# A change to a kernel

A Trainium2 kernel in raw Bass. Each change is traced through the code before it is run; then its result is given, and at the end why.

## The inputs

From the reference program:

~~~python
kernel_name = 'mk_adaln_d1_jaxref_r8_61d2ea'
~~~

The reference program's inputs, by name, type and shape:

~~~text
L0_attn_x: float32 [4, 512, 128]
L0_attn_Wd_q_w: float32 [128, 64]
L0_attn_Wd_q_b: float32 [64]
L0_attn_Wu_q_w: float32 [64, 128]
L0_attn_Wu_q_b: float32 [128]
L0_attn_Wq_r_w: float32 [64, 128]
L0_attn_Wq_r_b: float32 [128]
L0_attn_Wk_r_w: float32 [128, 128]
L0_attn_Wk_r_b: float32 [128]
L0_attn_Wd_kv_w: float32 [128, 64]
L0_attn_Wd_kv_b: float32 [64]
L0_attn_Wu_k_w: float32 [64, 128]
L0_attn_Wu_k_b: float32 [128]
L0_attn_Wu_v_w: float32 [64, 128]
L0_attn_Wu_v_b: float32 [128]
L0_attn_Wo_w: float32 [128, 128]
L0_attn_Wo_b: float32 [128]
L0_ffn_Wg: float32 [128, 8]
L0_ffn_W1: float32 [8, 128, 512]
L0_ffn_b1: float32 [8, 512]
L0_ffn_W2: float32 [8, 512, 128]
L0_ffn_b2: float32 [8, 128]
L0_c: float32 [4, 128]
L0_wmod: float32 [128, 768]
~~~

## The kernel

This version passes the check below. Parts that the changes do not touch are left out, as marked.

~~~python
import numpy as np
import concourse.bass as bass
from concourse import mybir
from contextlib import ExitStack
NB, L, D = 4, 512, 128
NT = NB * L
NH, HD = 16, 8
DC = 64
TC = L // 128
NS = NB * NH // 4
NE, FF, CAP = 8, 512, 2
TOP = NT * CAP // NE
FC = FF // 128
SC = TOP // 128
SCALE = 1.0 / 12.0
EPS = 1e-5
PART_Q = [0, 0, 0, 1, 1, 2]
PART_K = [1, 0, 2, 0, 1, 0]
PR = 8 * len(PART_Q)
HW = D + NE + D
ROUNDS = 15
EXACT = 10
EXP_BANKS = [(4, 5)[n] if n < 2 else (4, 5, 7)[(n + 1) % 3] for n in range(2 * 2 * TC)]
TURN_BANKS, LAST_TURN = (0, 2), 7
CHUNKS, SLOT_BANK = ((0, 2), (2, NE)), (2, 6)
M_GA, M_SB, M_CB, M_GB = range(4)
def build(nc, t, out):
    fp32, bf16, fp16, i32 = mybir.dt.float32, mybir.dt.bfloat16, mybir.dt.float16, mybir.dt.int32
    ACT = mybir.ActivationFunctionType
    ALU = mybir.AluOpType
    AX = mybir.AxisListType
    ds = bass.ds
    qs_dram = nc.dram_tensor("q_parts", [NB, len(PART_Q), 2, HD, 8, L], bf16, kind="Internal").ap()
    ks_dram = nc.dram_tensor("k_parts", [NB, len(PART_Q), 2, HD, 8, L], bf16, kind="Internal").ap()
    rows_dram = nc.dram_tensor("rows", [NT, HW], fp32, kind="Internal").ap()
    ctx = ExitStack()
    with ctx:
        def sb(name, shape, dt=fp32):
            return ctx.enter_context(nc.sbuf_tensor(name, shape, dt))
        def sem(name):
            return ctx.enter_context(nc.semaphore(name))
        X = sb("X", [128, NB * TC, D])
        cT = sb("cT", [D, NB])
        wmod = sb("wmod", [D, 6 * D])
        w_x = sb("w_x", [D, 3 * D])
        w_ct = sb("w_ct", [128, 5 * D])
# ... lines 47 to 53 left out
        wg_wide = sb("wg_wide", [D, 15 + 128])
        ident = sb("ident", [128, 128])
        se = sb("se", [D, 4, NB])
        modcol = sb("modcol", [D, 4, NB])
# ... lines 58 to 66 left out
        MQ, EK, MK, EQ = (sb(n, [128, 2, 2, L], bf16) for n in ("MQ", "EK", "MK", "EQ"))
# ... lines 68 to 71 left out
        PT = big[:, :].rearrange("p (u j c q) -> p u j c q", u=2, j=4, c=TC)
        VA = sb("VA", [128, 2, TC, 4, 32])
# ... lines 74 to 76 left out
        def carve():
            at = [0]
            def view(*shape, dt=fp32):
                n = int(np.prod(shape)) * (4 if dt in (fp32, i32) else 2) // 4
                v = big[:, at[0]:at[0] + n]
                at[0] += n
                assert at[0] <= 2 * 4 * TC * L
                v = v if dt == fp32 else v.bitcast(dt)
                names = "abcd"[:len(shape)]
                return v.rearrange(f"p ({' '.join(names)}) -> p {' '.join(names)}", **dict(zip(names, shape)))
            return view
# ... lines 88 to 93 left out
        def flat(buf, letters):
            axes = " ".join(letters)
            return buf[:].rearrange(f"p {axes} -> p ({axes})")
# ... lines 97 to 108 left out
        NSEG = 128 // NE
        NSEG_ACT = 13
# ... lines 111 to 129 left out
        tok32, warm = sb("tok32", [128, NSEG]), sb("warm", [128, 1])
        ones = sb("ones", [128, 128])
        ps = ctx.enter_context(nc.psum_tensor("ps", [128, 8, 512], fp32))
        l_x = [sem(f"l_x{b}") for b in range(NB)]
# ... lines 134 to 167 left out
        s_next, s_reach, s_found = sem("s_next"), sem("s_reach"), sem("s_found")
        s_one_ab, s_slot, s_idx, s_ones = sem("s_one_ab"), sem("s_slot"), sem("s_idx"), sem("s_ones")
        l_w1 = [sem(f"l_w1_{u}") for u in range(2)]
        l_w2 = [sem(f"l_w2_{u}") for u in range(2)]
# ... lines 172 to 176 left out
        def max_bank(u, n):
            return 2 * ((u + n + (n >= TC)) % 2)
        @block.sync
        def _(sp):
            sp.dma_start(cT[:], t["cT"]).then_inc(l_c, 16)
            sp.dma_start(wmod[:], t["wmod"]).then_inc(l_c, 16)
            sp.dma_start(ident[:], t["ident"]).then_inc(l_id, 16)
            for b in range(NB):
                sp.dma_start(X[:, b * TC:(b + 1) * TC, :],
# ... lines 186 to 199 left out
            def store_parts(b, u):
                for buf, dram, order, done, w in ((kp, ks_dram, PART_K, s_kl, w_k),
                                                  (qp, qs_dram, PART_Q, s_ql, w_q)):
                    sp.wait_ge(done, b + 1)
                    places = dram[b].rearrange("j a d h t -> (a d h) j t")
                    for p in range(3):
                        at = [j for j in range(len(order)) if order[j] == p]
                        step = at[1] - at[0] if len(at) > 1 else 1
                        sp.dma_start(
                            places[:, at[0]:at[-1] + 1:step, :],
                            buf[:, u, p, :].unsqueeze(1).to_broadcast([128, len(at), L])).then_inc(w[u], 16)
            def load_group(s, kbuf, qbuf, slot, done):
                for buf, part in ((kbuf, ks_dram), (qbuf, qs_dram)):
                    for half in range(2):
                        if isinstance(s, int):
                            src = part[s // 4:s // 4 + 1, :, half, :, 2 * (s % 4):2 * (s % 4) + 2, :]
                        else:
                            src = part[ds(s // 4, 1), :, half, :, ds((s % 4) * 2, 2), :]
                        rows = slice(64 * half, 64 * half + PR)
                        sp.dma_start(buf[rows, slot], src.rearrange("o j d i t -> (o j) d (i t)")).then_inc(done, 16)
            def load_max(s, slot):
                sp.wait_ge(s_parts, s + 1)
                for half in range(2):
                    for p in range(3):
                        r = 64 * half + PR + p
                        sp.dma_start(EQ[r:r + 1, slot].rearrange("p i q -> p (i q)"),
                                     mxp[8 * half:8 * half + 8, slot, p, :]).then_inc(l_e[slot], 16)
            def step(s, u, more_max=True, more=True):
                if more_max:
                    sp.wait_ge(s_mx, 8 * (s + 2))
                    load_group(s + 3, MK, MQ, 1 - u, l_m[1 - u])
                if more:
                    if not (isinstance(s, int) and s == 0):
                        sp.wait_ge(s_sc, 16 * s)
                    load_group(s + 1, EK, EQ, 1 - u, l_e[1 - u])
                    load_max(s + 1, 1 - u)
# ... lines 236 to 248 left out
            for u in range(2):
                sp.wait_ge(w_k[u], 16 + 96)
                sp.wait_ge(w_q[u], 16 + 96)
            step(0, 0)
            step(1, 1)
            with sp.Fori(1, NS // 2 - 2) as it:
                step(it * 2, 0)
                step(it * 2 + 1, 1)
            step(12, 0)
            step(13, 1, more_max=False)
            step(14, 0, more_max=False)
            sp.wait_ge(s_gate, 2)
            for b in range(NB):
# ... lines 262 to 271 left out
            def load_expert(e, u):
                if isinstance(e, int):
                    a, b = t["w1"][e], t["w2"][e]
                else:
                    a = t["w1"][ds(e, 1)].rearrange("o h f -> (o h) f")
                    b = t["w2"][ds(e, 1)].rearrange("o f h -> (o f) h")
                    sp.wait_ge(s_up, (e - 1) * FC)
                sp.dma_start(w1s[:, u, :], a).then_inc(l_w1[u], 16)
                if not isinstance(e, int):
                    sp.wait_ge(s_dn, (e - 1) * 2)
                sp.dma_start(w2s[:, u, :, :], b.rearrange("(c p) h -> p c h", p=128)).then_inc(l_w2[u], 16)
# ... lines 283 to 288 left out
        def _(pool):
# ... lines 290 to 302 left out
            nc.gpsimd.memset(VA[:, :, :, :, HD:HD + 1], 1.0).then_inc(s_prep, 1)
            nc.gpsimd.memset(ones[:], 1.0).then_inc(s_ones, 1)
            nc.gpsimd.memset(wg_wide[:], 0.0).then_inc(s_prep, 1)
            pool.wait_ge(s_prep, 3)
# ... lines 307 to 309 left out
            def rotate_q(b):
                pool.wait_ge(s_qt, b + 2)
                nc.gpsimd.tensor_tensor(qad[:], qcs[:], qss[:], ALU.add).then_inc(s_qad, 1)
            def parts_q(b, u, more=True):
                pool.wait_ge(s_qad, b + 2)
                pool.wait_ge(s_u, b + 2)
                nc.gpsimd.tensor_tensor(qf[:], qad[:], qu[:], ALU.add).then_inc(s_qf, 1)
                pool.wait_ge(s_qf, b + 2)
                pool.wait_ge(s_qh, b + 1)
                nc.gpsimd.tensor_tensor(qr[:], qf[:], qp[:, u, 0, :], ALU.subtract).then_inc(s_qr, 1)
                if more:
                    rotate_q(b + 1)
                pool.wait_ge(s_qm, b + 1)
                nc.gpsimd.tensor_tensor(qp[:, u, 2, :], qr[:], qp[:, u, 1, :], ALU.subtract).then_inc(s_ql, 1)
# ... lines 324 to 327 left out
            parts_q(NB - 2, 0)
            parts_q(NB - 1, 1, more=False)
            pool.wait_ge(s_prep, 2)
            def values(s, u):
                if not (isinstance(s, int) and s < 2):
                    pool.wait_ge(s_pv, s - 1)
                pool.sem_inc(s_held, 1)
                src = (Vall[:, s // 4, s % 4] if isinstance(s, int)
                       else Vall[:, ds(s // 4, 1), ds(s % 4, 1)].rearrange("p a b c d -> p (a b c) d"))
                nc.gpsimd.tensor_copy(VA[:, u, :, :, 0:HD],
                                      src.rearrange("p c (j d) -> p c j d", d=HD)).then_inc(s_va, 1)
# ... lines 339 to 368 left out
            def rstd_2(b):
                t4 = slice(b * TC, (b + 1) * TC)
                pool.wait_ge(s_v2, b + 1)
                nc.gpsimd.tensor_tensor(rstd2[:, t4], var2[:, t4], mhalf[:, 0:TC], ALU.pow).then_inc(s_r2, 1)
            def rows_2(b):
                pool.wait_ge(s_xn2, b + 1)
                rows = rw[:, b * TC:(b + 1) * TC, 0:D]
                scale, shift = (modrow[:, b:b + 1, m * D:(m + 1) * D].to_broadcast([128, TC, D]) for m in (M_CB, M_SB))
                nc.gpsimd.tensor_tensor(rows, xn2[:, b % 2], scale, ALU.mult).then_inc(s_xm2, 1)
                pool.wait_ge(s_xm2, b + 1)
                nc.gpsimd.tensor_tensor(rows, rows, shift, ALU.add).then_inc(s_h2, 1)
# ... lines 380 to 389 left out
            def gather(e, tiles=range(SC)):
                if e >= 2 and tiles[0] == 0:
                    pool.wait_ge(s_gg, e - 1)
                for c in tiles:
                    pool.indirect_dma_start(
                        out=ex[:, e % 2, c, :], out_offset=None, in_=rows_dram,
                        in_offset=bass.IndirectOffsetOnAxis(ap=idx[:, e, c:c + 1], axis=0)).then_inc(g_in[e % 2], 16)
            def scatter(e):
                if e > 0:
                    pool.wait_ge(w_sc[(e - 1) % 2], (e - 1) // 2 * 64 + 64)
                for c in range(SC):
                    if c % (SC // 2) == 0:
                        pool.wait_ge(s_yo, 2 * e + c // (SC // 2) + 1)
                    pool.indirect_dma_start(
                        out=out_rows, out_offset=bass.IndirectOffsetOnAxis(ap=idx[:, e, c:c + 1], axis=0),
                        in_=ys[:, e % 2, c, :], in_offset=None, compute_op=ALU.add).then_inc(w_sc[e % 2], 16)
# ... lines 406 to 422 left out
        def _(act):
            act.wait_ge(l_c, 32)
            nc.scalar.activation(se[:, 0, :], cT[:], ACT.Exp, scale=-1.0).then_inc(s_silu, 1)
            def modrow_out(b):
                act.wait_ge(s_mod, b + 2)
                nc.scalar.activation(modrow[:, b, :], ps[:, 2 + b % 2, :], ACT.Copy).then_inc(s_modr, 1)
# ... lines 429 to 431 left out
            def h_out(b):
                act.wait_ge(s_T, b + 1)
                nc.scalar.activation(hT[:, b, :], ps[:, 6 + b % 2, :], ACT.Identity,
                                     bias=modcol[:, 0, b:b + 1], scale=modcol[:, 1, b:b + 1]).then_inc(s_hT, 1)
            def ct_out(b):
                act.wait_ge(s_CT, b + 1)
                nc.scalar.activation(ct[:, b, :], ps[:, b % 2, :], ACT.Identity, bias=bcol[:, 0:1]).then_inc(s_ct, 1)
# ... lines 439 to 462 left out
            def max_out(s):
                act.wait_ge(s_mt, s + 1)
                if not (isinstance(s, int) and s == 0):
                    act.wait_ge(s_parts, s)
                nc.scalar.activation(mxn[:], ps[0:16, 7, 0:128], ACT.Copy).then_inc(s_mn, 1)
            def out_copy(s):
                act.wait_ge(s_pv, s + 1)
                if not (isinstance(s, int) and s == 0):
                    act.wait_ge(s_ot, s)
                nc.scalar.activation(osb[:], ps[:, 6, :], ACT.Copy).then_inc(s_oe, 1)
            def gates_out(b):
                act.wait_ge(s_gl, b + 1)
                cols = slice(b * TC * NE, (b + 1) * TC * NE)
                nc.scalar.activation(ge[:, cols], ps[:, 1, cols], ACT.Exp, scale=-1.0).then_inc(s_ge, 1)
            def step(s, u, prev=True, more_max=True, last=False, banks=EXP_BANKS):
                for n in range(16):
                    if n == 0 and prev:
                        out_copy(s - 2)
                    if n == 2 and more_max:
                        max_out(s + 1)
                    if n == 9 and last:
                        out_copy(14)
                    if n in (7, 13) and last:
                        gates_out(n // 8)
                    i, kc, half = n // 8, (n // 2) % 4, n % 2
                    if n == 0 and not (isinstance(s, int) and s < 2):
                        act.wait_ge(s_pv, s - 1)
                    act.wait_ge(s_sc, 16 * s + n + 1)
                    nc.scalar.activation(PT[:, u, 2 * i + half, kc, :], ps[:, banks[n], :], ACT.Exp,
                                         scale=SCALE).then_inc(s_ex, 1)
            max_out(0)
            max_out(1)
            step(0, 0, prev=False, more_max=False)
            step(1, 1, prev=False)
            with act.Fori(1, NS // 2 - 1) as it:
                step(it * 2, 0)
                step(it * 2 + 1, 1)
            step(14, 0, banks=(4, 5) * 8)
            step(15, 1, more_max=False, last=True, banks=(4, 5) * 8)
            out_copy(15)
            gates_out(2)
# ... lines 504 to 507 left out
            nc.scalar.activation(tok32[:], tok16[:], ACT.Copy).then_inc(s_tok, 1)
            act.wait_ge(s_ones, 1)
            nc.scalar.activation(warm[:], ones[:, 0:1], ACT.Gelu)
            for n, (first, last) in enumerate(CHUNKS):
                if n == 1:
# ... lines 513 to 522 left out
            def gelu(e, u):
                if not (isinstance(e, int) and e < 2):
                    act.wait_ge(s_dn, (e - 1) * 2)
                for f in range(FC):
                    act.wait_ge(s_up, e * FC + f + 1)
                    bias = b1c[:, e, f:f + 1] if isinstance(e, int) else b1c[:, ds(e, 1), f]
                    nc.scalar.activation(hid[:, u, f, :], ps[:, 1 + f, :], ACT.Gelu, bias=bias).then_inc(s_gelu, 1)
# ... lines 530 to 535 left out
        def _(dve):
# ... lines 537 to 542 left out
            def moments(b):
                t4 = slice(b * TC, (b + 1) * TC)
                dve.wait_ge(l_x[b], 16)
                for n in range(b * TC, (b + 1) * TC):
                    ins = nc.vector.bn_stats(stat[:, n, :], X[:, n, :])
                ins.then_inc(s_stat, 1)
                dve.wait_ge(s_stat, 2 * b + 1)
                for n in range(b * TC, (b + 1) * TC):
                    ins = nc.vector.bn_aggr(mv[:, n, :], stat[:, n, :])
                ins.then_inc(s_stat, 1)
                dve.wait_ge(s_stat, 2 * b + 2)
                nc.vector.tensor_scalar_add(var[:, t4], mv[:, t4, 1], EPS).then_inc(s_ln, 1)
            def norm(b):
                dve.wait_ge(s_rstd, b + 1)
                for n in range(b * TC, (b + 1) * TC):
                    ins = nc.vector.tensor_scalar(xn[:, n, :], X[:, n, :], mv[:, n, 0:1], rstd[:, n:n + 1],
                                                  ALU.subtract, ALU.mult)
                ins.then_inc(s_xn, 1)
# ... lines 561 to 588 left out
            def values_out(b):
                dve.wait_ge(s_V, b + 1)
                nc.vector.tensor_tensor(
                    Vall[:, b], ps[:, 4 + b % 2, :].rearrange("p (c g d) -> p g c d", c=TC, g=4),
                    bv_row[:].rearrange("p (g d) -> p g d", g=4).unsqueeze(2).to_broadcast([128, 4, TC, 32]),
                    ALU.add).then_inc(s_vd, 1)
# ... lines 595 to 600 left out
            def rotate_k(b):
                dve.wait_ge(s_kAB, b + 1)
                nc.vector.scalar_tensor_tensor(out=kcs[:], in0=ps[:, 2, :], scalar=bcol[:, 5:6], in1=cos_t[:],
                                               op0=ALU.add, op1=ALU.mult)
                nc.vector.scalar_tensor_tensor(out=kss[:], in0=ps[:, 3, :], scalar=bcol[:, 6:7], in1=sin_t[:],
                                               op0=ALU.add, op1=ALU.mult).then_inc(s_kt, 1)
            def parts_k(b, u, more=True):
                dve.wait_ge(s_kt, b + 2)
                nc.vector.tensor_tensor(kad[:], kcs[:], kss[:], ALU.add).then_inc(s_kad, 1)
# ... lines 610 to 630 left out
            def normed(s, bank):
                dve.wait_ge(s_ot, s + 1)
                o = ps[:, bank, :].rearrange("p (a d) -> p a d", d=32)
                nc.vector.reciprocal(rs[:].unsqueeze(2), o[:, :, HD:HD + 1]).then_inc(s_rs, 1)
                dve.wait_ge(s_rs, s + 1)
                dst = (An[:, s // 4, :, s % 4, :] if isinstance(s, int) else
                       An[:, ds(s // 4, 1), :, ds(s % 4, 1), :].rearrange("p a q g c -> p (a q g) c"))
                nc.vector.tensor_tensor(
                    dst.rearrange("p q (j d) -> p q j d", d=HD),
                    o.rearrange("p (q j) d -> p q j d", j=4)[:, :, :, 0:HD],
                    rs[:].rearrange("p (q j) -> p q j", j=4).unsqueeze(3).to_broadcast([128, TC, 4, HD]),
                    ALU.mult).then_inc(s_no, 1)
            def maxima(s, u, n):
                if n == 0 and not (isinstance(s, int) and s < 2):
                    dve.wait_ge(s_mt, s - 1)
                dve.wait_ge(s_mx, 8 * s + n + 1)
                nc.vector.tensor_reduce(mx[:, u, :].rearrange("p (h a) -> p h a", h=2)[:, :, n],
                                        ps[:, max_bank(u, n):max_bank(u, n) + 2, :], AX.X, ALU.max,
                                        negate=True).then_inc(s_mxd, 1)
            def step(s, u, prev=True, more_max=True):
                for n in range(8):
                    if n == TC and prev:
                        normed(s - 2, TURN_BANKS[u])
                    if more_max:
                        maxima(s + 2, u, n)
# ... lines 656 to 671 left out
            def normed_2(b):
                dve.wait_ge(s_r2, b + 1)
                if b >= 2:
                    dve.wait_ge(s_xm2, b - 1)
                    dve.wait_ge(s_h2t, b - 1)
                for c in range(TC):
                    n = b * TC + c
                    ins = nc.vector.tensor_scalar(xn2[:, b % 2, c, :], x2[:, n, :], mv2[:, n, 0:1], rstd2[:, n:n + 1],
                                                  ALU.subtract, ALU.mult)
                ins.then_inc(s_xn2, 1)
            def a_out(b):
                dve.wait_ge(s_aT, b + 1)
                if b >= 2:
                    dve.wait_ge(s_y, b - 1)
                nc.vector.tensor_copy(aT[:, b % 2, :], ps[:, 0, :]).then_inc(s_aTe, 1)
            def h2_out(b):
                dve.wait_ge(s_h2t, b + 1)
                if b >= 2:
                    dve.wait_ge(s_gl, b - 1)
                nc.vector.tensor_scalar(h2T[:, b % 2, :], ps[:, 2, :], modcol[:, 3, b:b + 1], modcol[:, 2, b:b + 1],
                                        ALU.mult, ALU.add).then_inc(s_h2e, 1)
            def gates_in(b):
                cols = slice(b * TC * NE, (b + 1) * TC * NE)
                dve.wait_ge(s_ge, b + 1)
                nc.vector.tensor_scalar_add(ge[:, cols], ge[:, cols], 1.0).then_inc(s_g1, 1)
                dve.wait_ge(s_g1, b + 1)
                nc.vector.reciprocal(rw[:, b * TC:(b + 1) * TC, D:D + NE],
                                     ge[:, cols].rearrange("p (n e) -> p n e", e=NE)).then_inc(s_g, 1)
# ... lines 700 to 703 left out
            parts_k(NB - 2, 0)
            parts_k(NB - 1, 1, more=False)
            for n in range(3, 8):
                maxima(0, 0, n)
            for n in range(8):
                maxima(1, 1, n)
            step(0, 0, prev=False)
            step(1, 1, prev=False)
            with dve.Fori(1, NS // 2 - 1) as it:
                step(it * 2, 0)
                step(it * 2 + 1, 1)
            dve.wait_ge(s_xb, 1)
            a_out(0)
# ... lines 717 to 742 left out
            def counts(now):
                for j in range(3):
                    ins = nc.vector.tensor_scalar(ge3[:, j, :], sv, now[:, j:j + 1].bitcast(fp32), None, ALU.is_ge,
                                                  ALU.add, accum_out=cnt3[:, j:j + 1])
                ins.then_inc(s_cnt, 1)
            def reach(k):
                dve.wait_ge(s_tot, k + 1)
                nc.vector.tensor_scalar(reach3, ps[:, 0, 0:3], float(TOP), None, ALU.is_ge, ALU.add,
                                        accum_out=reached).then_inc(s_reach, 1)
                dve.wait_ge(s_reach, k + 1)
# ... lines 753 to 779 left out
            def link(ins):
                step_[0] += 1
                ins.then_inc(s_tk, 1)
                dve.wait_ge(s_tk, step_[0])
            link(nc.vector.tensor_scalar(gt, sv, base.bitcast(fp32), None, ALU.is_gt, ALU.add, accum_out=cnt_gt))
            link(nc.vector.tensor_scalar(eq, sv, base.bitcast(fp32), None, ALU.is_equal))
            dve.wait_ge(s_ones, 1)
            nc.vector.tensor_tensor_scan(ep, ones[:], eq, 0.0, ALU.mult, ALU.add).then_inc(s_sel, 1)
            dve.wait_ge(s_selp, 1)
            link(nc.vector.tensor_scalar(lim1, ps[:, 0, 0:1], -1.0, float(TOP), ALU.mult, ALU.add))
            link(nc.vector.tensor_tensor(lim, lim1, ps[:, 0, 1:2], ALU.subtract))
            link(nc.vector.scalar_tensor_tensor(out=junk, in0=ep, scalar=lim, in1=eq, op0=ALU.is_le, op1=ALU.mult))
            link(nc.vector.tensor_tensor(sel, junk, gt, ALU.add))
            nc.vector.tensor_tensor_scan(pp, ones[:], sel, 0.0, ALU.mult, ALU.add).then_inc(s_sel, 1)
            dve.wait_ge(s_selp, 2)
            nc.vector.scalar_tensor_tensor(out=junk, in0=pp, scalar=ps[:, 0, 2:3], in1=sel, op0=ALU.add,
# ... lines 796 to 802 left out
            def rows_up(e, u):
                dve.wait_ge(s_gt, e + 1)
                nc.vector.tensor_copy(exT[:, u, :], ps[:, 0, :]).then_inc(s_gx, 1)
            def factors(e, u):
                if not (isinstance(e, int) and e < 2):
                    dve.wait_ge(s_yo, (e - 1) * 2)
                g = ex[:, u, :, D + e:D + e + 1] if isinstance(e, int) else ex[:, u, :, ds(e + D, 1)]
                nc.vector.tensor_tensor(gg[:, u], ex[:, u, :, D + NE:HW], g.to_broadcast([128, SC, D]),
                                        ALU.mult).then_inc(s_gg, 1)
# ... lines 812 to 826 left out
                    rest = a_n.rearrange("p (e s) a -> p e s a", s=NSEG)[:, :, NSEG_ACT:NSEG, :]
                    nc.vector.tensor_tensor(rest, rest, tok16[:, NSEG_ACT:NSEG].unsqueeze(1).unsqueeze(3).to_broadcast(
                        [128, last - first, NSEG - NSEG_ACT, 16]), ALU.mult)
                nc.vector.tensor_tensor(one_b[:, t16, :], posb_h[:, t16].unsqueeze(2).to_broadcast([128, width, 32]),
                                        iota32[:].unsqueeze(1).to_broadcast([128, width, 32]),
                                        ALU.is_equal).then_inc(s_one_ab, 1)
                if n == 1:
                    rows_up(0, 0)
                dve.wait_ge(s_slot, 3 * n + 3)
                for w in range(4):
                    nc.vector.tensor_copy(
                        idx[32 * w:32 * w + 32, first:last, :],
                        ps[0:32, SLOT_BANK[n] + 1, first * 16:last * 16].rearrange(
                            "p (e c w) -> p e c w", c=4, w=4)[:, :, :, w]).then_inc(s_idx, 1)
            def gated(e, u):
                b2v = b2r[:, e:e + 1, :] if isinstance(e, int) else b2r[:, ds(e, 1), :]
                for h in range(2):
                    tiles = slice(h * SC // 2, (h + 1) * SC // 2)
                    dve.wait_ge(s_dn, e * 2 + h + 1)
                    nc.vector.tensor_tensor(yb[:, u, tiles], ps[:, 5 + h, 0:TOP // 2].rearrange("p (c d) -> p c d", d=D),
                                            b2v.to_broadcast([128, SC // 2, D]), ALU.add).then_inc(s_yb, 1)
                    if h == 0:
                        dve.wait_ge(s_gg, e + 1)
                        if not (isinstance(e, int) and e < 2):
                            dve.wait_ge(w_sc[u], (e // 2) * 64)
                    dve.wait_ge(s_yb, e * 2 + h + 1)
                    nc.vector.tensor_tensor(ys[:, u, tiles], yb[:, u, tiles], gg[:, u, tiles],
                                            ALU.mult).then_inc(s_yo, 1)
            factors(0, 0)
            rows_up(1, 1)
            factors(1, 1)
            gated(0, 0)
            with dve.Fori(0, NE // 2 - 1) as it:
                for u in (1, 0):
                    e = it * 2 + 2 - u
                    rows_up(e + 1, 1 - u)
                    factors(e + 1, 1 - u)
                    gated(e, u)
            gated(NE - 1, 1)
        @block.tensor
        def _(pe):
            mm = nc.tensor.matmul
            pe.wait_ge(s_silu, 4)
            for j, m in enumerate((0, 1, 3, 4)):
                ins = mm(ps[:, 4, j * NB:(j + 1) * NB], wmod[:, m * D:(m + 1) * D], se[:, 3, :], start=True, stop=True)
            ins.then_inc(s_mod, 1)
            def modrows(b):
                if b >= 2:
                    pe.wait_ge(s_modr, b - 1)
                mm(ps[:, 2 + b % 2, :], se[:, 3, b:b + 1].to_broadcast([D, 128]), wmod[:, 2 * D:6 * D],
                   start=True, stop=True).then_inc(s_mod, 1)
            modrows(0)
            modrows(1)
            pe.wait_ge(l_id, 16)
            pe.wait_ge(s_modc, 2)
            for n in range(NB + 2):
                if n < NB:
                    b = n
                    pe.wait_ge(s_xn, b + 1)
                    if b >= 2:
                        pe.wait_ge(s_hT, b - 1)
                    for c in range(TC):
                        ins = nc.tensor.transpose(ps[:, 6 + b % 2, c * 128:(c + 1) * 128], xn[:, b * TC + c, :],
                                                  ident[:])
                    ins.then_inc(s_T, 1)
                if 1 <= n <= NB:
                    b = n - 1
                    pe.wait_ge(s_hT, b + 1)
                    if b == 0:
                        pe.wait_ge(l_w, 48)
                    if b >= 2:
                        pe.wait_ge(s_ct, b - 1)
                    mm(ps[:, b % 2, :], w_x[:, 0:D], hT[:, b, :], start=True, stop=True).then_inc(s_CT, 1)
                if n >= 2:
                    b = n - 2
                    pe.wait_ge(s_ct, b + 1)
                    if b >= 2:
                        pe.wait_ge(s_vd, b - 1)
                    for c in range(TC):
                        ins = mm(ps[:, 4 + b % 2, c * 128:(c + 1) * 128], ct[64:128, b, c * 128:(c + 1) * 128],
                                 w_ct[64:128, 4 * D:5 * D], start=True, stop=True)
                    ins.then_inc(s_V, 1)
                if 2 <= n < NB:
                    modrows(n)
            pe.wait_ge(s_modr, NB)
            with pe.Fori(0, NB) as b:
                h_b = hT[:, ds(b, 1), :].rearrange("p o t -> p (o t)")
                c_b = ct[:, ds(b, 1), :].rearrange("p o t -> p (o t)")
                pe.wait_ge(s_kt, b + 1)
                mm(ps[:, 2, :], w_x[:, D:2 * D], h_b, start=True, stop=True)
                mm(ps[:, 3, :], w_x[:, 2 * D:3 * D], h_b, start=True, stop=True).then_inc(s_kAB, 1)
                pe.wait_ge(s_vd, NB)
                pe.wait_ge(s_kf, b + 1)
                mm(ps[:, 5, :], w_ct[:, 3 * D:4 * D], c_b, start=True, stop=True).then_inc(s_kc, 1)
                pe.wait_ge(s_qt, b + 1)
                mm(ps[:, 6, :], w_ct[:, D:2 * D], c_b, start=True, stop=True)
                mm(ps[:, 7, :], w_ct[:, 2 * D:3 * D], c_b, start=True, stop=True).then_inc(s_qAB, 1)
                pe.wait_ge(s_u, b + 1)
                mm(ps[:, 4, :], w_ct[:, 0:D], c_b, start=True, stop=True).then_inc(s_qc, 1)
            def max_unit(s, u, n):
                i, qc = n // 4, n % 4
                if n == 0:
                    pe.wait_ge(l_m[u], (s // 2 + 1) * 64)
                if n == TC + 1:
                    if not (isinstance(s, int) and s < 4):
                        pe.wait_ge(s_no, s - 3)
                elif not (isinstance(s, int) and 8 * s + n < 2):
                    pe.wait_ge(s_mxd, 8 * s + n - (n != TC))
                for half in range(2):
                    rows = slice(64 * half, 64 * half + PR)
                    ins = mm(ps[:, max_bank(u, n) + half, :], MQ[rows, u, i, qc * 128:(qc + 1) * 128],
                             MK[rows, u, i, :], start=True, stop=True)
                ins.then_inc(s_mx, 1)
            def max_turn(s, u):
                pe.wait_ge(s_mxd, 8 * s + 8)
                if not (isinstance(s, int) and s == 0):
                    pe.wait_ge(s_mn, s)
                nc.tensor.transpose(ps[0:16, 7, 0:128], mx[:, u, :], ident[:]).then_inc(s_mt, 1)
            def exp_unit(s, u, n, banks=EXP_BANKS):
                i, kc, half = n // 8, (n // 2) % 4, n % 2
                if n == 0:
                    pe.wait_ge(l_e[u], (s // 2 + 1) * 160)
                if banks is EXP_BANKS and n == 4:
                    pe.wait_ge(s_mn, s + 2)
                elif banks is EXP_BANKS and n > 4:
                    pe.wait_ge(s_ex, 16 * s + n - 2)
                elif not (isinstance(s, int) and 16 * s + n < 2):
                    pe.wait_ge(s_ex, 16 * s + n - 1)
                rows = slice(64 * half, 64 * half + PR + 3)
                mm(ps[:, banks[n], :], EK[rows, u, i, kc * 128:(kc + 1) * 128], EQ[rows, u, i, :],
                   start=True, stop=True).then_inc(s_sc, 1)
            def weigh(s, u, kc, cols=slice(0, L)):
                if cols.start:
                    pass
                else:
                    pe.wait_ge(s_ex, 16 * s + 2 * kc + 10)
                if kc == 0 and not cols.start:
                    pe.wait_ge(s_va, s + 1)
                    if not (isinstance(s, int) and s == 0):
                        pe.wait_ge(s_oe, s)
                for j in range(4):
                    ins = mm(ps[32 * j:32 * j + 32, 6, cols], VA[:, u, kc, j, :], PT[:, u, j, kc, cols],
                             start=kc == 0 and not cols.start, stop=kc == TC - 1 and cols.stop == L)
                if kc == TC - 1 and cols.stop == L:
                    ins.then_inc(s_pv, 1)
            def out_turn(s, bank):
                pe.wait_ge(s_oe, s + 1)
                if bank == LAST_TURN:
                    pe.wait_ge(s_mn, NS)
                    pe.wait_ge(s_no, s)
                else:
                    pe.wait_ge(s_mxd, 8 * s + 8 * 4 + TC - 1)
                for c in range(TC):
                    ins = nc.tensor.transpose(ps[:, bank, c * 128:(c + 1) * 128], osb[:, c * 128:(c + 1) * 128], ident[:])
                ins.then_inc(s_ot, 1)
            def turn_a(b):
                pe.wait_ge(s_no, 4 * b + 4)
                if b >= 1:
                    pe.wait_ge(s_aTe, b)
                for c in range(TC):
                    ins = nc.tensor.transpose(ps[:, 0, c * 128:(c + 1) * 128],
                                              An[:, b, c].rearrange("p g d -> p (g d)"), ident[:])
                ins.then_inc(s_aT, 1)
            def project(b):
                pe.wait_ge(s_aTe, b + 1)
                if b >= 1:
                    pe.wait_ge(s_x2, b)
                if b == NB - 1:
                    pe.wait_ge(s_ge, b)
                for c in range(TC):
                    ins = mm(ps[:, 1, c * 128:(c + 1) * 128], aT[:, b % 2, c * 128:(c + 1) * 128],
                             wo_g[:, b, :], start=True, stop=True)
                ins.then_inc(s_y, 1)
            def turn_h(b):
                pe.wait_ge(s_xn2, b + 1)
                if b >= 1:
                    pe.wait_ge(s_h2e, b)
                for c in range(TC):
                    ins = nc.tensor.transpose(ps[:, 2, c * 128:(c + 1) * 128], xn2[:, b % 2, c, :], ident[:])
                ins.then_inc(s_h2t, 1)
            def route_top(b):
                pe.wait_ge(s_h2e, b + 1)
                for c in range(TC):
                    n = b * TC + c
                    ins = mm(ps[:, 3, 0:128], wg_wide[:, 15 - n:143 - n], h2T[:, b % 2, c * 128:(c + 1) * 128],
                             start=n == 0, stop=n == NB * TC - 1)
                if b == NB - 1:
                    ins.then_inc(s_lg, 1)
            def route_gates(b):
                pe.wait_ge(s_x2, max(b, NB - 2) + 1)
                if b >= 1:
                    pe.wait_ge(s_ge, b)
                for c in range(TC):
                    n = b * TC + c
                    ins = mm(ps[:, 1, n * NE:(n + 1) * NE], h2T[:, b % 2, c * 128:(c + 1) * 128], wg[:],
                             start=True, stop=True)
                ins.then_inc(s_gl, 1)
            def keep_warm(n):
                for _ in range(n):
                    mm(ps[:, 4, :], ident[:], wmod[:, 0:512], start=True, stop=True)
            def beside_14(n):
                for at, stage, b in ((0, turn_a, 0), (1, project, 0), (2, turn_a, 1), (4, project, 1),
                                     (5, turn_a, 2), (7, project, 2)):
                    if n == at:
                        stage(b)
            def step(s, u, prev=True, prev2=True, more_max=True, turn=True, beside=None, banks=EXP_BANKS):
                for n in range(8):
                    if n == 1 and turn:
                        max_turn(s + 1, 1 - u)
                    if n == 4 and prev2:
                        out_turn(s - 2, TURN_BANKS[u] if more_max else LAST_TURN)
                    if more_max:
                        max_unit(s + 2, u, n)
                    exp_unit(s, u, 2 * n, banks)
                    exp_unit(s, u, 2 * n + 1, banks)
                    if prev:
                        weigh(s - 1, 1 - u, n // 2, slice(n % 2 * (L // 2), (n % 2 + 1) * (L // 2)))
                    if beside is not None:
                        beside(n)
            pe.wait_ge(s_kt, NB + 1)
            for n in range(8):
                max_unit(0, 0, n)
            for done in (s_kf, s_u, s_qt):
                pe.wait_ge(done, NB + 1)
            max_turn(0, 0)
            for n in range(8):
                max_unit(1, 1, n)
            max_turn(1, 1)
            step(0, 0, prev=False, prev2=False, turn=False)
            step(1, 1, prev2=False)
            with pe.Fori(1, NS // 2 - 1) as it:
                step(it * 2, 0)
                step(it * 2 + 1, 1)
            pe.wait_ge(s_mxd, 8 * NS)
            pe.wait_ge(s_gate, 2)
            pe.wait_ge(s_prep, 4)
            step(14, 0, more_max=False, beside=beside_14, banks=(4, 5) * 8)
            for n in range(8):
                if n == 4:
                    out_turn(13, LAST_TURN)
                exp_unit(15, 1, 2 * n, (4, 5) * 8)
                exp_unit(15, 1, 2 * n + 1, (4, 5) * 8)
                if n < TC:
                    weigh(14, 0, n)
                elif n > TC:
                    weigh(15, 1, n - TC - 1)
                if n in (0, 3, 7):
                    turn_h(n // 3)
                elif n in (2, 5):
                    route_top(n // 3)
                    route_gates(n // 3)
                elif n == 6:
                    out_turn(14, LAST_TURN)
            weigh(15, 1, TC - 1)
            route_top(2)
            out_turn(15, LAST_TURN)
            route_gates(2)
            turn_a(3)
            project(3)
            keep_warm(1)
            turn_h(3)
            route_top(3)
            route_gates(3)
            pe.wait_ge(l_top, 16 * 8)
            with pe.Fori(0, ROUNDS // 5) as it:
                for v in range(5):
                    pe.wait_ge(s_cnt, it * 5 + v + 1)
                    mm(ps[:, 0, 0:3], same_e[:], cnt3, start=True, stop=True).then_inc(s_tot, 1)
            pe.wait_ge(s_sel, 1)
            mm(ps[:, 0, 0:1], same_e[:], cnt_gt, start=True, stop=True)
            mm(ps[:, 0, 1:2], lower[:], ep[:, 127:128], start=True, stop=True).then_inc(s_selp, 1)
            pe.wait_ge(s_sel, 2)
            mm(ps[:, 0, 2:3], lower[:], pp[:, 127:128], start=True, stop=True).then_inc(s_selp, 1)
            pe.wait_ge(s_sel, 3)
            pe.wait_ge(s_ge, NB)
            nc.tensor.transpose(ps[:, 1, 0:128], junk, ident[:]).then_inc(s_selp, 1)
            def turn(e, u):
                pe.wait_ge(g_in[u], (e // 2 + 1) * 64)
                if not (isinstance(e, int) and e == 0):
                    pe.wait_ge(s_gx, e)
                for c in range(SC):
                    ins = nc.tensor.transpose(ps[:, 0, c * 128:(c + 1) * 128], ex[:, u, c, 0:D], ident[:])
                ins.then_inc(s_gt, 1)
            def up(e, u, chunks):
                if 0 in chunks:
                    pe.wait_ge(s_gx, e + 1)
                    pe.wait_ge(l_w1[u], (e // 2 + 1) * 16)
                for f in chunks:
                    if not (isinstance(e, int) and e == 0):
                        pe.wait_ge(s_gelu, (e - 1) * FC + f + 1)
                    mm(ps[:, 1 + f, :], w1s[:, u, f * 128:(f + 1) * 128], exT[:, u, :],
                       start=True, stop=True).then_inc(s_up, 1)
            TURN_AT = 5
            for n, (first, last) in enumerate(CHUNKS):
                if n == 1:
                    keep_warm(4)
                pe.wait_ge(s_one_ab, n + 1)
                if n == 1:
                    pe.wait_ge(s_one_t, 1)
                for e in range(first, last):
                    if n == 1 and e == TURN_AT:
                        turn(0, 0)
                    for s in range(NSEG):
                        ins = mm(ps[0:16, SLOT_BANK[n], 32 * e:32 * e + 32], one_a[:, e * NSEG + s, :],
                                 one_b[:, e * NSEG + s, :], start=s == 0, stop=s == NSEG - 1)
                ins.then_inc(s_slot, 1)
                pe.wait_ge(s_slot, 3 * n + 2)
                for e in range(first, last):
                    ins = nc.tensor.transpose(ps[0:32, SLOT_BANK[n] + 1, 16 * e:16 * e + 16],
                                              slots[0:16, 32 * e:32 * e + 32], ident[0:16, 0:16])
                ins.then_inc(s_slot, 1)
            def down(e, u):
                pe.wait_ge(s_gelu, e * FC + FC)
                pe.wait_ge(l_w2[u], (e // 2 + 1) * 16)
                for c in range(SC):
                    h, at = c // (SC // 2), c % (SC // 2)
                    if at == 0 and not (isinstance(e, int) and e == 0):
                        pe.wait_ge(s_yb, e * 2 + h - 1)
                    for f in range(FC):
                        ins = mm(ps[:, 5 + h, at * 128:(at + 1) * 128], hid[:, u, f, c * 128:(c + 1) * 128],
                                 w2s[:, u, f, :], start=f == 0, stop=f == FC - 1)
                    if at == SC // 2 - 1:
                        ins.then_inc(s_dn, 1)
            def expert(e, u):
                up(e, u, range(1, FC - 1))
                turn(e + 1, 1 - u)
                up(e, u, range(FC - 1, FC))
                up(e + 1, 1 - u, range(1))
                down(e, u)
            up(0, 0, range(FC))
            turn(1, 1)
            up(1, 1, range(1))
            pe.wait_ge(s_idx, 8)
            down(0, 0)
            with pe.Fori(0, NE // 2 - 1) as it:
                expert(it * 2 + 1, 1)
                expert(it * 2 + 2, 0)
            up(NE - 1, 1, range(1, FC))
            down(NE - 1, 1)
def tables():
    ids = np.arange(D // 2, dtype=np.float32)
    theta = (np.float32(10000.0) ** (np.float32(-2.0) * ids) / np.float32(D // 2)).astype(np.float32)
    r = np.arange(L, dtype=np.float32)[None, :] * theta[:, None]
    cos, sin = np.repeat(np.cos(r), 2, 0), np.repeat(np.sin(r), 2, 0)
    sin[0::2] *= -1.0
    return cos.astype(np.float32), sin.astype(np.float32)
def kernel(**inputs):
    import concourse.bacc as bacc
    from concourse.bass_utils import run_bass_kernel_spmd as run
    a = {k.replace("L0_attn_", "").replace("L0_ffn_", "").replace("L0_", ""): np.asarray(v) for k, v in inputs.items()}
    order = np.array([(8 * half + h8) * HD + d for half in range(2) for d in range(HD) for h8 in range(8)])
    swapped = order ^ 1
    vorder = np.array([(8 * half + 2 * g + i) * HD + d
                       for g in range(4) for i in range(2) for half in range(2) for d in range(HD)])
    none = np.zeros((DC, D), np.float32)
    cos, sin = tables()
    part = np.arange(128)
    seg = part // (128 // NE)
    arrays = {
        "x": a["x"],
        "cT": a["c"].T,
        "wmod": a["wmod"],
        "w_x": np.concatenate([a["Wd_q_w"], a["Wd_kv_w"], a["Wk_r_w"][:, order], a["Wk_r_w"][:, swapped]], 1),
        "w_ct": np.concatenate([
            np.concatenate([a["Wu_q_w"][:, order], a["Wq_r_w"][:, order], a["Wq_r_w"][:, swapped], none, none], 1),
            np.concatenate([none, none, none, a["Wu_k_w"][:, order], a["Wu_v_w"][:, vorder]], 1)], 0),
        "bcol": np.stack([np.concatenate([a["Wd_q_b"], a["Wd_kv_b"]]), a["Wu_q_b"][order], a["Wq_r_b"][order],
                          a["Wq_r_b"][swapped], a["Wu_k_b"][order], a["Wk_r_b"][order], a["Wk_r_b"][swapped]], 1),
        "brow": np.stack([a["Wu_v_b"][vorder], a["Wo_b"]]),
        "cos": cos[order], "sin": sin[order],
        "wo": a["Wo_w"][vorder, :],
        "wg": a["Wg"],
        "ident": np.eye(128, dtype=np.float32),
        "w1": a["W1"], "w2": a["W2"], "b2": a["b2"],
        "b1c": a["b1"].reshape(NE, FC, 128).transpose(2, 0, 1),
        "same_e": (seg[:, None] == seg[None, :]).astype(np.float16),
        "lower": ((seg[:, None] == seg[None, :]) & (part[:, None] < part[None, :])).astype(np.float32),
        "scale_t": np.tile(2.0 ** (2 * np.arange(ROUNDS - 1, -1, -1)), (128, 1)).astype(np.float32),
        "cand_t": np.tile(np.append(np.array([1, 2, 3, 0]) * 4 ** np.arange(ROUNDS - 1, -1, -1)[:, None], [[0] * 4], 0),
                          (128, 1, 1)).astype(np.int32),
        "iota32": np.tile(np.arange(32), (128, 1)).astype(np.float16),
        "tok16": (np.arange(128 // NE)[None, :] * 128 + part[:, None]).astype(np.float16),
    }
    arrays = {k: np.ascontiguousarray(v) for k, v in arrays.items()}
    nc = bacc.Bacc("TRN2", target_bir_lowering=False, num_devices=1)
    t = {k: nc.dram_tensor("in_" + k, list(v.shape), mybir.dt.from_np(v.dtype), kind="ExternalInput").ap()
         for k, v in arrays.items()}
    out = nc.dram_tensor("out", [NB, L, D], mybir.dt.float32, kind="ExternalOutput").ap()
    build(nc, t, out)
    r = run(nc, [{"in_" + k: v for k, v in arrays.items()}], core_ids=[0])
    return r.results[0]["out"]
~~~

## The check

Each version is built for the chip and then run in the instruction-level simulator with its race detector on. The run must end, and the outputs must be finite and agree with the reference within bounds. A version can fail by a data race, a semaphore race, a deadlock, NaN or inf, wrong values, a read of memory that it has not written, or a refusal by the build. The simulator fills memory that was never written with NaN and refuses most reads of bytes that still belong to an earlier tile.

## Change 1, to the kernel above

~~~diff
--- before.py
+++ after.py
@@ -1024,6 +1024,10 @@
             def keep_warm(n):
                 for _ in range(n):
                     mm(ps[:, 4, :], ident[:], wmod[:, 0:512], start=True, stop=True)
+            warm_x = ones[:].bitcast(bf16)
+            def stay_warm(n):
+                for _ in range(n):
+                    mm(ps[:, 6, 0:256], warm_x[:, 0:128], warm_x, start=True, stop=True)
             def beside_14(n):
                 for at, stage, b in ((0, turn_a, 0), (1, project, 0), (2, turn_a, 1), (4, project, 1),
                                      (5, turn_a, 2), (7, project, 2)):
@@ -1038,9 +1042,9 @@
                     if more_max:
                         max_unit(s + 2, u, n)
                     exp_unit(s, u, 2 * n, banks)
-                    exp_unit(s, u, 2 * n + 1, banks)
                     if prev:
                         weigh(s - 1, 1 - u, n // 2, slice(n % 2 * (L // 2), (n % 2 + 1) * (L // 2)))
+                    exp_unit(s, u, 2 * n + 1, banks)
                     if beside is not None:
                         beside(n)
             pe.wait_ge(s_kt, NB + 1)
@@ -1049,10 +1053,12 @@
             for done in (s_kf, s_u, s_qt):
                 pe.wait_ge(done, NB + 1)
             max_turn(0, 0)
+            pe.wait_ge(s_ones, 1)
             for n in range(8):
                 max_unit(1, 1, n)
+                stay_warm(4)
             max_turn(1, 1)
-            step(0, 0, prev=False, prev2=False, turn=False)
+            step(0, 0, prev=False, prev2=False, turn=False, beside=lambda n: stay_warm(4))
             step(1, 1, prev2=False)
             with pe.Fori(1, NS // 2 - 1) as it:
                 step(it * 2, 0)
~~~

### Trace

1. The diff, in order.
- Hunk 1 adds `warm_x = ones[:].bitcast(bf16)` and `stay_warm(n)`, which writes PSUM bank 6, columns 0:256, all partitions, with no increment.
- Hunk 2 moves `weigh(s - 1, ...)` in PE `step` from after `exp_unit(2n+1)` to before it (bank 6, PT, VA, `s_ex`, `s_va`, `s_oe`, `s_pv`).
- Hunk 3 adds `pe.wait_ge(s_ones, 1)`, `stay_warm(4)` after each `max_unit(1, 1, n)`, and `stay_warm(4)` beside each n of `step(0, 0)`.

2. Are the operands legal and written? `ones` is [128, 128] fp32, so the bf16 view is [128, 256]. Stationary [128, 128] and moving [128, 256] give [128, 256] fp32, 1024 bytes, inside one 2 KiB bank. The words are 0x3F800000, so the halves are 0 and 1.0 and every sum is finite. The writer is `memset(ones[:], 1.0).then_inc(s_ones, 1)` on Pool, and PE waits for 1 first. That memset precedes Pool's `parts_q` work and depends on nothing from this point of PE.

3. Does any engine still read bank 6 when the first `stay_warm` writes? Earlier users are the transposes into `6 + b % 2`, read by `h_out`, and `mm(ps[:, 6, :], w_ct[:, D:2 * D], ...)`. PE passes `s_hT` up to NB before its CT matmuls finish, covering `h_out`. The q readers signal `s_qt`; PE reuses bank 6 in the Fori after `s_qt >= b + 1`, so the count starts at 1 and NB + 1 = 5 covers all four batches. The loop `for done in (s_kf, s_u, s_qt)` waits for 5 before the new code. The reading instructions are left out, yet this count is the one that protects each overwrite of the q products in banks 6 and 7.

4. Could a later reader meet a `stay_warm` write? The reader is `out_copy(s - 2)`, first run at ACT step 2, waiting for `s_pv >= 1`. `s_pv` is first raised by `weigh(0)` at n=7 of PE step 1, after the last `stay_warm` (step 0, n=7). The Trainium skill states that matmuls start and complete in program order, so none is outstanding then.

5. Do the written bits spoil the accumulation? `stay_warm` sets bits in columns 0:256. At step 1, n=0, `weigh(0, 0, 0, slice(0, 256))` has start=True for each j, clearing the whole bank in each of four quadrants. At n=1 columns 256:512 use start=False on clear bits and overwrite. At n=2 kc=1 adds. No `stay_warm` lies between these. Row tiles: `stay_warm` and `weigh` both use 128 rows; the 64-row-offset units write banks 0 to 3, 4, 5 and 7, so no different row tile shares bank 6.

6. Does the moved `weigh` read PT early? It needs `s_ex >= 16(s-1) + 2kc + 10`. For s=1, kc=0 that is 10, covering exps 8 and 9 (j=2, 3). For kc=3 it is 16, the last exp of step 0. For s=8, kc=3 it is 128. All waits travel with the call; the second column half follows the first on PE.

7. Can the new order deadlock? `exp_unit(s, 1)` now stands behind `weigh(s - 1)`, which waits for `s_oe >= s - 1`, that is `out_copy(s - 2)`. ACT runs it before exp 0 of step s, needing `s_pv >= s - 1` and `s_ot >= s - 2`. At s=2 these are 1 and 0; at s=8, 7 and 6; at s=14, 13 and 12. PE raised both in step s-1. ACT's `max_out(s + 1)` comes only at its n=2. `s_va >= s` needs `values(s - 1)`, which waits for `s_pv >= s - 2`, also already met. The largest `s_ex` demand is 16s, all exps of the previous step, with their scores issued.

8. Are the overwrites still guarded? ACT writes PT[u] in step s after `s_pv >= s - 1`; Pool writes VA after `s_pv`; `weigh` writes bank 6 after `s_oe`. Raising `s_pv` one matmul earlier still attaches it to the last reader. `exp_unit(2n+1)` keeps its `s_ex` wait: n=5 reuses bank 4 after `s_ex >= 16s + 3`, covering exp 2.

9. Step 14 with banks (4, 5) swaps the same pair; `beside_14` still follows both exps. At n=0 `weigh(13)` needs `s_oe >= 13`, given by `out_copy(12)` before ACT's exp 0. `max_parts` is left out, but its position relative to the swap is unchanged, since `max_turn` stays ahead of n=1's pair.

10. No fault emerges. The riskiest new access is the first `stay_warm` write to bank 6, closed by `pe.wait_ge(done, NB + 1)` on `s_qt`, with the start=True of `weigh(0)` closing the bits. The forecast is a pass.

Verdict before the run: it passes the check (chance of passing: 93 in 100).

### Result

The version passed the check. It also gave the right result on a Trainium2 chip.

## Why change 1 passed

A near version produced NaN or inf:

~~~text
NonfiniteError: wmod has 112 nan elements, 0.1708984375%
~~~

From that version to this one:

~~~diff
--- before.py
+++ after.py
@@ -1025,9 +1025,8 @@
                 for _ in range(n):
                     mm(ps[:, 4, :], ident[:], wmod[:, 0:512], start=True, stop=True)
-            warm_w = ident[:].bitcast(bf16)[:, 0:128]
-            warm_x = wmod[:].bitcast(bf16)[:, 0:512]
+            warm_x = ones[:].bitcast(bf16)
             def stay_warm(n):
                 for _ in range(n):
-                    mm(ps[:, 6, :], warm_w, warm_x, start=True, stop=True)
+                    mm(ps[:, 6, 0:256], warm_x[:, 0:128], warm_x, start=True, stop=True)
             def beside_14(n):
                 for at, stage, b in ((0, turn_a, 0), (1, project, 0), (2, turn_a, 1), (4, project, 1),
@@ -1055,9 +1054,10 @@
                 pe.wait_ge(done, NB + 1)
             max_turn(0, 0)
+            pe.wait_ge(s_ones, 1)
             for n in range(8):
                 max_unit(1, 1, n)
-                stay_warm(3)
+                stay_warm(4)
             max_turn(1, 1)
-            step(0, 0, prev=False, prev2=False, turn=False, beside=lambda n: stay_warm(2))
+            step(0, 0, prev=False, prev2=False, turn=False, beside=lambda n: stay_warm(4))
             step(1, 1, prev2=False)
             with pe.Fori(1, NS // 2 - 1) as it:
~~~

The change could most easily break in what the warm-up matmuls read. A bf16 view of an fp32 tensor exposes the low 16 bits of each word as numbers. The line that keeps this right is `warm_x = ones[:].bitcast(bf16)`. Each word of `ones` is 0x3F800000, so its halves are 0 and 1.0. `pe.wait_ge(s_ones, 1)` orders the reads after the memset.

The near version streamed `wmod[:].bitcast(bf16)[:, 0:512]`. That is 128 x 512 = 65536 elements, and 112 of them are exactly the message's 0.1708984375%. Half are low mantissa halves. With even bits, about 1 in 256 of those would have an all-ones exponent, some 128 elements, which is close to 112. So `wmod` is loaded and finite as fp32, but not in this view. The rule comes from the message: the checker refuses a non-finite operand of such a matmul, even where the result is thrown away.

The result in bank 6 is discarded by `start=kc == 0 and not cols.start` in `weigh`. By the PSUM page of the Trainium skill, that start clears the bank's bits in each quadrant written. The columns 256:512 then overwrite. Bank 6 is free beforehand through the `s_qt` wait for `NB + 1`.

The trace in hindsight. The forecast was right. Step 2 decided it: it split 0x3F800000 into halves 0 and 1.0 and found the writer and the wait. The counts 5 for `s_qt`, 10, 16 and 128 for `s_ex`, and 7 and 6 at s=8 all hold.

Step 10 ranked the bank 6 write as the riskiest access, while the near run points to the bf16 view, which step 2 had already closed. Step 3 rested on left-out lines for the q readers and for the first `s_qt` increment. Step 2 rested on left-out Pool lines before the memset. Step 9 rested on `max_parts`, also left out. The pass settles these three doubts for the simulator, and the correct result on the chip agrees.

To carry over. When a dummy matmul reads an fp32 tensor through a bf16 bitcast, work out both 16-bit halves of its words: arbitrary fp32 data can give NaN or inf in the low halves, and the checker stops on the operand even if the product is never used.
